# A change to a kernel

A Trainium2 kernel in raw Bass. Each change is traced through the code before it is run; then its result is given, and at the end why.

## The inputs

From the reference program:

~~~python
kernel_name = 'mk_early_fusion_d1_tok_img768_r4_7f7ecd'
~~~

The reference program's inputs, by name, type and shape:

~~~text
x: float32 [16, 3, 224, 224]
txt: float32 [16, 512, 192]
L0_tok_W: float32 [192, 768]
L0_tok_b: float32 [192]
L0_attn_W_in: float32 [192, 902]
L0_attn_conv_w: float32 [512, 4]
L0_attn_conv_b: float32 [512]
L0_attn_dt_bias: float32 [6]
L0_attn_A_log: float32 [6]
L0_attn_D: float32 [6]
L0_attn_norm_w: float32 [384]
L0_attn_W_out: float32 [384, 192]
L0_ffn_Ws: float32 [192, 9]
L0_ffn_bs: float32 [9]
L0_ffn_W1: float32 [9, 192, 768]
L0_ffn_b1: float32 [9, 768]
L0_ffn_W2: float32 [9, 768, 192]
L0_ffn_b2: float32 [9, 192]
~~~

## The kernel

This version passes the check below. Parts that the changes do not touch are left out, as marked.

~~~python
import numpy as np
from contextlib import ExitStack
import concourse.bass as bass
from concourse import mybir
TIMES = 16
N_PATCH = 196
N_TEXT = 512
POSITIONS = N_PATCH + N_TEXT
D = 192
DK0 = 128
DK1 = D - DK0
P = 128
POS_TILE = P // TIMES
GT = 3
GROUPS = -(-POSITIONS // (POS_TILE * GT))
TILES = GROUPS * GT
TOKENS = POSITIONS * TIMES
ROWS = TILES * P
D_INNER = 384
HEADS = 6
HEADDIM = 64
D_STATE = 64
PIX = 768
EXPERTS = 9
D_FF = 768
FCH = D_FF // P
SLOT_TILES = TOKENS // P + EXPERTS
# ... lines 28 to 30 left out
X_SCALE = 2.0 ** 10
PK = 2 * D
E_ROWS = DK1 + 2
class Group:
    def __init__(self, j, r, cycle=2):
        self.j, self.r, self.cycle = j, r, cycle
        self.par = r % 2
    @property
    def n(self):
        return self.j * self.cycle + self.r
    def shift(self, d):
        q = self.r + d
        return Group(self.j + q // self.cycle, q % self.cycle, self.cycle)
# ... lines 44 to 49 left out
class Chain:
    def __init__(self, eng, sem, n, per):
        self.eng, self.sem, self.n, self.per, self.k = eng, sem, n, per, 0
    def step(self, ins):
        self.k += 1
        ins.then_inc(self.sem, 1)
    def sync(self):
        at_least(self.eng, self.sem, self.n * self.per + self.k)
    def link(self, ins):
        self.step(ins)
        self.sync()
    def done(self):
        assert self.k == self.per, (self.k, self.per)
def build_kernel(nc, x, txt, tok_W, tok_b, W_in, conv_w, conv_b, dt_bias, A_log, D_skip, norm_w, W_out,
                 Ws, bs, W1, b1, W2, b2, out):
    f32, bf16, f16, i32 = mybir.dt.float32, mybir.dt.bfloat16, mybir.dt.float16, mybir.dt.int32
    ALU, ACT, AX = mybir.AluOpType, mybir.ActivationFunctionType, mybir.AxisListType
    h_rows = nc.dram_tensor("h_rows", (ROWS, D), f32).ap()
# ... lines 68 to 71 left out
    with ctx:
# ... lines 73 to 83 left out
        ones = sb("ones", [P, P])
# ... lines 85 to 92 left out
        magnitude, magnitude_all, bits, scale, inverse = [sb(n, [P, 4]) for n in
                                                          ("magnitude", "magnitude_all", "bits", "scale", "inverse")]
        inv_h, inv_out, g_scale, neg_inv_out, inv_logit, inv_in, inv_in2 = [
            sb(n, [P, 1]) for n in ("inv_h", "inv_out", "g_scale", "neg_inv_out", "inv_logit", "inv_in", "inv_in2")]
        sizes, sizes2 = sb("sizes", [P, EXPERTS + 1]), sb("sizes2", [P, EXPERTS + 1])
        g_scale_row = sb("g_scale_row", [2, P], f16)
# ... lines 99 to 116 left out
        b1_in, b1_hi, b1_lo = sb("b1_in", [P, B1C]), sb("b1_hi", [P, B1C], f16), sb("b1_lo", [P, B1C], f16)
        B2P = EXPERTS * D // B2R
        b2_in, b2_hi, b2_lo = sb("b2_in", [B2P, B2R]), sb("b2_hi", [B2P, B2R], f16), sb("b2_lo", [B2P, B2R], f16)
        HALF = 8 * 224
        RB = 2 * 3 * 14
        ET = N_PATCH // 2
# ... lines 123 to 137 left out
        arena = sb("arena", [P, ARENA])
        stage = arena[:, 0:STAGE]
        XTW = RB * 14
        XT = [[arena[:, STAGE + (2 * r + u) * XTW:STAGE + (2 * r + u + 1) * XTW] for u in range(2)] for r in range(2)]
        patch_WT = arena[:, STAGE + 4 * XTW:STAGE + 4 * XTW + 6 * D].rearrange("p (c i d) -> p c i d", c=3, i=2)
        class Area:
            def __init__(self, at=0):
                self.at = at
            def take(self, size, parts=P):
                a = arena[0:parts, self.at:self.at + size]
                self.at += size
                assert self.at <= ARENA, self.at
                return a
        ar = Area(STAGE)
        k3 = lambda ap, w: ap.rearrange("p (k w) -> p k w", w=w)
        h_in = [k3(ar.take(GT * D), D) for _ in range(2)]
        xn32 = k3(ar.take(GT * D), D)
        xn_h = k3(ar.take(GT * D).bitcast(f16), PK)
        xAC = ar.take(GT * P).bitcast(f16).rearrange("p (a k t) -> p a k t", a=2, k=GT)
        xDD = ar.take(GT * P // 2).bitcast(f16).rearrange("p (k t) -> p k t", k=GT)
        xE = ar.take(GT * P // 2).bitcast(f16).rearrange("p (k t) -> p k t", k=GT)
        zs = [k3(ar.take(GT * D_INNER), D_INNER) for _ in range(2)]
        xs = [k3(ar.take(GT * D_INNER), D_INNER) for _ in range(2)]
        Bs = [ar.take(GT * P, D_STATE) for _ in range(2)]
        Cs = [ar.take(GT * P, D_STATE) for _ in range(2)]
        rows_flat = [ar.take(GT * ROW_W) for _ in range(2)]
        rows = [k3(r, ROW_W) for r in rows_flat]
        rows_h = [k3(r.bitcast(f16), 2 * ROW_W) for r in rows_flat]
        n32 = k3(ar.take(GT * D), D)
        nAC = ar.take(GT * P).bitcast(f16).rearrange("p (a k t) -> p a k t", a=2, k=GT)
        nD = ar.take(GT * P // 2).bitcast(f16).rearrange("p (k t) -> p k t", k=GT)
        nE = ar.take(GT * P // 2).bitcast(f16).rearrange("p (k t) -> p k t", k=GT)
        decay_in = ar.take(GT * HEADS * TIMES)
        decay = ar.take(GT * HEADS * TIMES)
        G_m = k3(ar.take(GT * P), P)
        M_all = ar.take(GT * HEADS * P).rearrange("p (k h t) -> p k h t", k=GT, h=HEADS)
# ... lines 174 to 203 left out
        seg0, count, before, total_e, tiles_e, tile_end, slot0 = [rt.take(EXPERTS) for _ in range(7)]
# ... lines 205 to 208 left out
        SL = SLOT_TILES
        sums, = [rt.take(2 * SL)]
        row_f, empty, time_f, past = rt.take(SL), rt.take(SL), rt.take(SL), rt.take(SL * EXPERTS).rearrange("p (i e) -> p i e", e=EXPERTS)
# ... lines 212 to 230 left out
        ps = ctx.enter_context(nc.psum_tensor("ps", [P, 8, 512], f32))
# ... lines 232 to 236 left out
        ld_b = sem("ld_b")
        mx_v = sem("mx_v")
        mx_done = sem("mx_done")
        sc_v = sem("sc_v")
        sc_g = sem("sc_g")
        cv_hi = sem("cv_hi")
        cv_lo = sem("cv_lo")
        bias_v = sem("bias_v")
        ld_pix = sems("ld_pix", 2)
        txt_copied = sem("txt_copied")
        pad_zeroed = sem("pad_zeroed")
# ... lines 248 to 255 left out
        pix_ev_a = sem("pix_ev_a")
        pix_ev_v = sem("pix_ev_v")
        emb_mm = sem("emb_mm")
        emb_v = sem("emb_v")
        st_emb = sems("st_emb", 2)
# ... lines 261 to 324 left out
        two_mm = sem("two_mm")
        mix_c = sem("mix_c")
        mix_done = sem("mix_done")
        block = ctx.enter_context(nc.Block())
# ... lines 329 to 335 stand in the diff
        MX_FIRST, MX_V = 8, 13
        SC_ROUTER, SC_ALL = 18, 29
        DT_LINKS = 9 + LOG1P_TERMS - 1
        RT_COUNT, RT_SLOT = 16, 35
        SM_LINKS = 8
        WP_BANKS = ((0, 5), (5, 5), (10, 4))
        T2_BANK = (2, 3, 4)
        Y_BANK = (7, 6, 7)
        O_BANK, O_COL = (1, 1, 0), (0, D, 0)
        def pix_move(group, u, q, w0, nw_):
            src = ps[:, 1 + 3 * u + q, 0:nw_ * RB].rearrange("p (w r) -> p w r", r=RB)
            dst = XT[group.par][u].rearrange("p (r w) -> p w r", w=14)[:, w0:w0 + nw_]
            return dst, src
        def valid(group, total=GROUPS):
            n = group.n
            return not isinstance(n, int) or 0 <= n < total
        LOOP0, LOOP1 = 6, 28
        SLOT_LOOP0, SLOT_LOOP1 = 4, 92
        def pipeline(eng, step, first=-1, loop0=LOOP0, loop1=LOOP1, last=GROUPS + 3, cycle=2):
            for n in range(first, loop0):
                step(Group(n // cycle, n % cycle, cycle))
            with eng.Fori(loop0 // cycle, loop1 // cycle) as j:
                for r in range(cycle):
# ... lines 359 to 365 stand in the diff
                between()
# ... lines 367 to 375 stand in the diff
            pipeline(eng, step, -2, SLOT_LOOP0, SLOT_LOOP1, SLOT_TILES + 1, 4)
        def slot_valid(group):
            return valid(group, SLOT_TILES)
        def form_M(eng, k):
            g = G_m[:, k, :].rearrange("p (n j) -> p n j", j=TIMES).unsqueeze(1).to_broadcast([P, HEADS, POS_TILE, TIMES])
            d = decay.rearrange("p (k h j) -> p k h j", k=GT, h=HEADS)[:, k].unsqueeze(2).to_broadcast([P, HEADS, POS_TILE, TIMES])
            return eng.tensor_tensor(M_all[:, k].rearrange("p h (n j) -> p h n j", j=TIMES), g, d, ALU.mult)
        @block.sync
        def _(sp):
            sp.dma_start(patch_W, tok_W.rearrange("(a p) k -> p a k", a=2)).then_inc(ld_pw, 16)
            sp.dma_start(pix[0], x_blocks[0:RB, 0:HALF]).then_inc(ld_pix[0], 16)
            sp.dma_start(pix[1], x_blocks[0:RB, HALF:2 * HALF]).then_inc(ld_pix[1], 16)
            def load_pix(group):
                for u in range(2):
# ... lines 390 to 393 left out
                    sp.dma_start(pix[u], x_blocks[bass.ds(row0, RB), u * HALF:(u + 1) * HALF]).then_inc(ld_pix[u], 16)
            def load_stage(e):
                one = lambda ap: ap[bass.ds(e, 1)].rearrange("a p f -> p (a f)") if len(ap.shape) == 3 else ap[bass.ds(e, 1)]
                sp.dma_start(stage[:, 0:D_FF], one(W1[:, 0:DK0, :])).then_inc(ld_stage, 16)
                for i in range(2):
                    sp.dma_start(stage[i * DK1:(i + 1) * DK1, D_FF:2 * D_FF], one(W1[:, DK0:D, :])).then_inc(ld_stage, 16)
# ... lines 400 to 403 left out
            def patch_step(s):
# ... lines 405 to 407 left out
                if valid(prv, 8):
                    for b in range(2):
                        entry = prv.n * 2 + b
                        if not isinstance(entry, int):
                            entry = sp.snap(entry)
                        at_least(sp, emb_v, 2 * prv.n + b + 1)
                        sp.dma_start(emb_rows[:, bass.ds(entry, 1)], hp[b].unsqueeze(1)).then_inc(st_emb[b], 16)
                e = s.shift(1).n
                if not isinstance(e, int):
# ... lines 417 to 427 stand in the diff
                    row0 = sp.snap(row0)
                return dst, row0, s
            def load_h(group):
                dst, row0, s = load_rows(h_in[group.par], group, ld_h)
                at_least(sp, x32_done, group.n - 1)
                sp.dma_start(dst, h_rows[bass.ds(row0, GT * P), :].rearrange("(k p) d -> p k d", p=P)).then_inc(ld_h[group.par], 16)
            def load_res(group):
                dst, row0, s = load_rows(rows[group.par][:, :, D:2 * D], group, ld_res)
                at_least(sp, st_rows[group.par], 16 * group.j)
                sp.dma_start(dst, h_rows[bass.ds(row0, GT * P), :].rearrange("(k p) d -> p k d", p=P)).then_inc(ld_res[group.par], 16)
            def store_rows(group):
# ... lines 439 to 442 left out
                sp.dma_start(ffn_rows[bass.ds(row0, GT * P), :].rearrange("(k p) d -> p k d", p=P), rows[group.par]).then_inc(st_rows[group.par], 16)
            def step(group):
                if valid(group.shift(2)):
                    load_h(group.shift(2))
                if valid(group.shift(-3)):
                    store_rows(group.shift(-3))
                if valid(group.shift(-1)):
                    load_res(group.shift(-1))
                e = split_of(group)
                if e is not None:
                    if e + 1 < EXPERTS:
                        sp.wait_ge(cv_hi, e + 1)
                        sp.wait_ge(cv_lo, e + 1)
                        load_stage(e + 1)
                if e == 1:
                    sp.wait_ge(bias_v, 4)
                    for r, (one, two) in enumerate(((b1_hi, b2_hi), (b1_lo, b2_lo))):
                        sp.dma_start(b1_rows[r].rearrange("(p c) -> p c", c=B1C), one[:, :]).then_inc(st_b, 16)
                        sp.dma_start(b2_rows[r].rearrange("(p c) -> p c", c=B2R), two[:, :]).then_inc(st_b, 16)
# ... lines 462 to 468 stand in the diff
        @block.gpsimd
        def _(pool):
            pool.memset(zeros, 0.0).then_inc(prep_g, 1)
            pool.memset(ident[:, :], 0.0).then_inc(prep_g, 1)
# ... lines 473 to 480 left out
            pool.dma_start(h_rows[TOKENS:ROWS, :].rearrange("(p a) d -> p (a d)", p=96),
                           zeros[0:96, :]).then_inc(pad_zeroed, 16)
            blocks = [[-TIMES, POS_TILE], [0, TIMES]]
            up_blocks = [[TIMES, POS_TILE], [0, TIMES]]
            pool.affine_select(out=later[:, :], in_=later[:, :], compare_op=ALU.is_gt, fill=0.0, base=0,
# ... lines 486 to 488 left out
            pool.wait_ge(prep_g, 9)
            pool.affine_select(out=later[:, :], in_=later[:, :], compare_op=ALU.is_ge, fill=0.0, base=TIMES - 1,
                               pattern=up_blocks, channel_multiplier=-1).then_inc(prep_g, 1)
            pool.affine_select(out=causal[:, :], in_=causal[:, :], compare_op=ALU.is_ge, fill=0.0, base=0,
# ... lines 493 to 506 stand in the diff
                settle(pool, settled_g)
                neg, shift, mean = {id(rs1): (neg1, shift1, mv1), id(rs2): (neg2, shift2, mv2), id(rsy): (None, None, None)}[id(dst)]
                tmp = {id(rs1): var1, id(rs2): var2, id(rsy): ms}[id(dst)]
                ch.link(pool.tensor_scalar(tmp, src, scale / times ** 2, EPS / times ** 2, ALU.mult, ALU.add))
# ... lines 511 to 520 left out
            def step(group):
                nxt, prv, pp = group.shift(1), group.shift(-1), group.shift(-2)
                if valid(prv):
                    at_least(pool, dec_done, prv.n + 1)
                    at_least(pool, Gm_done, prv.n + 1)
                    at_least(pool, y_mm, 3 * prv.n)
                    form_M(pool, 1).then_inc(M_g, 1)
                if valid(nxt):
                    at_least(pool, x32_done, nxt.n)
                if valid(nxt):
                    power(mv1.rearrange("p (k s) -> p s k", s=2)[:, 1, :], rs1, ln1_p, nxt, 1.0, ln1_c, 6 * (nxt.n + 1), X_SCALE)
                if valid(prv):
                    form_M(pool, 2).then_inc(M_g, 1)
                if valid(nxt):
                    at_least(pool, xhi_done, nxt.n + 1)
                    lo_parts(xn_h, xn32).then_inc(xlo_done, 1)
                if valid(pp):
                    at_least(pool, n32_done, pp.n)
                if valid(pp):
                    power(mv2.rearrange("p (k s) -> p s k", s=2)[:, 1, :], rs2, ln2_p, pp, 1.0, ln2_c, 6 * (pp.n + 1), X_SCALE)
                if valid(pp):
                    at_least(pool, nhi_done, pp.n + 1)
                    lo_parts(rows_h[pp.par], n32).then_inc(nlo_done, 1)
                if valid(prv):
                    power(ssq, rsy, rsy_c, prv, 1.0 / D_INNER, sq_done, 3 * (prv.n + 1))
                if valid(group):
                    at_least(pool, silu_done, 4 * group.n + 3)
                    at_least(pool, y1_done, 3 * group.n)
                    for k in range(GT):
                        ins = pool.tensor_tensor(
                            xD[:, k, :].rearrange("p (h e) -> p h e", h=HEADS),
# ... lines 552 to 557 stand in the diff
            pool.iota(iota_q, [[1, P]], base=0, channel_multiplier=0, allow_small_or_imprecise_dtypes=True).then_inc(rt_g, 1)
            pool.iota(iota_i, [[1, SL]], base=0, channel_multiplier=0, allow_small_or_imprecise_dtypes=True).then_inc(rt_g, 1)
            pool.iota(iota_i16, [[1, SL]], base=0, channel_multiplier=0, allow_small_or_imprecise_dtypes=True).then_inc(rt_g, 1)
            pool.iota(row_p1, [[1, 1]], base=1, channel_multiplier=1, allow_small_or_imprecise_dtypes=True).then_inc(rt_g, 1)
            pool.memset(earlier_rows[:, :], 1.0).then_inc(rt_g, 1)
            pool.wait_ge(rt_g, 5)
            pool.affine_select(out=earlier_rows[:, :], in_=earlier_rows[:, :], compare_op=ALU.is_gt, fill=0.0, base=0,
# ... lines 565 to 575 left out
            def scatter(t):
# ... lines 577 to 582 left out
                pool.indirect_dma_start(out_rows, bass.IndirectOffsetOnAxis(ap=ids_out[:, t.r:t.r + 1], axis=0),
                                        mixed[t.par], None,
                                        bounds_check=TOKENS - 1, oob_is_err=False).then_inc(f_out[t.r], 16)
# ... lines 586 to 592 left out
        def _(act):
# ... lines 594 to 609 left out
            act.dma_start(bs_in[:, :], bs.rearrange("(a c) -> a c", a=1)).then_inc(ld_w, 16)
            act.dma_start(nw, norm_w.rearrange("(c p) -> p c", p=P), allow_slow_non_contiguous=True).then_inc(ld_w, 16)
            act.dma_start(b1_in[:, :], b1.rearrange("e f -> (e f)").rearrange("(p c) -> p c", c=B1C)).then_inc(ld_b, 16)
            act.dma_start(b2_in[:, :], b2.rearrange("e f -> (e f)").rearrange("(p c) -> p c", c=B2R)).then_inc(ld_b, 16)
# ... lines 614 to 619 stand in the diff
                    act.dma_start(WsE[DK1 + r:DK1 + r + 1, :], bs_h[:, r * EXPERTS:(r + 1) * EXPERTS]).then_inc(ld_w, 16)
            def patch_step(s):
                if valid(s, 8):
# ... lines 623 to 630 stand in the diff
                def tanh(q):
                    if not valid(group):
                        return
                    at_least(act, proj_mm, 4 * group.n + q + 1)
# ... lines 635 to 639 left out
                    if q < 3:
                        act.activation(zs[par][:, q, :], ps[:, b, 0:384], ACT.Tanh, scale=inv_in[:, 0:1])
                        act.activation(xs[par][:, q, :], ps[:, b + 1, 0:384], ACT.Tanh, scale=inv_in[:, 0:1]).then_inc(th_done, 1)
                    else:
                        act.activation(Bs[par], ps[0:D_STATE, b, 0:384], ACT.Tanh, scale=inv_in[0:D_STATE, 0:1])
                        act.activation(Cs[par], ps[0:D_STATE, b + 1, 0:384], ACT.Tanh, scale=inv_in[0:D_STATE, 0:1]).then_inc(th_done, 1)
# ... lines 646 to 653 left out
                def move_y(k):
# ... lines 655 to 659 left out
                    act.activation(yT[:, k, :], ps[:, T2_BANK[k], 0:384], ACT.Copy).then_inc(t2_ev, 1)
                def move_split(AC, DD, E, sem_):
                    act.activation(AC, ps[:, 0, 0:384].bitcast(f16).rearrange("p (a k t) -> p a k t", a=2, k=GT), ACT.Copy).then_inc(sem_, 1)
                    src = ps[:, 1, 0:192].bitcast(f16).rearrange("p (k t) -> p k t", k=GT)
                    act.activation(DD, src, ACT.Copy).then_inc(sem_, 1)
                    act.activation(E[0:DK1], src[0:DK1], ACT.Copy).then_inc(sem_, 1)
# ... lines 666 to 670 left out
                if valid(prv):
# ... lines 672 to 674 left out
                    act.activation(decay, ps[:, 6, 0:GT * HEADS * TIMES], ACT.Exp).then_inc(E_done, 1)
                tanh(1)
                square(0)
                if valid(nxt):
# ... lines 679 to 681 left out
                    for k in range(GT):
                        last = act.activation(xn32[:, k, :], h_in[nxt.par][:, k, :], ACT.Identity, scale=rs1[:, k:k + 1], bias=shift1[:, k:k + 1])
                    last.then_inc(x32_done, 1)
                    at_least(act, x32_done, nxt.n + 1)
                    act.activation(xn_h[:, :, 0:D], xn32, ACT.Copy).then_inc(xhi_done, 1)
                if valid(p3):
                    at_least(act, lg_read, p3.n + 1)
                    act.activation(le_, ld_, ACT.Exp, scale=inv_logit[:, 0:1]).then_inc(sm_exp, 1)
# ... lines 690 to 700 left out
                if valid(pp):
                    at_least(act, ln2_p, 4 * (pp.n + 1))
                    at_least(act, nlo_done, pp.n)
                    for k in range(GT):
                        last = act.activation(n32[:, k, :], rows[pp.par][:, k, D:2 * D], ACT.Identity, scale=rs2[:, k:k + 1], bias=shift2[:, k:k + 1])
                    last.then_inc(n32_done, 1)
                    at_least(act, n32_done, pp.n + 1)
                    act.activation(rows_h[pp.par][:, :, 0:D], n32, ACT.Copy).then_inc(nhi_done, 1)
# ... lines 709 to 712 left out
                if e is not None:
                    act.wait_ge(ld_stage, 64 * (EXPERTS + e + 1))
                    act.wait_ge(sc_v, SC_ALL)
                    act.activation(W1A[:, e, :], stage[:, 0:D_FF], ACT.Identity, scale=scale[:, 2:3])
                    act.activation(W1D[:, e, :], stage[:, D_FF:2 * D_FF], ACT.Identity, scale=scale[:, 2:3])
                    act.activation(W2hi[:, e].rearrange("p c d -> p (c d)"), stage[:, 2 * D_FF:STAGE], ACT.Identity, scale=scale[:, 3:4]).then_inc(cv_hi, 1)
            pipeline(act, step)
            act.wait_ge(rt_g, 4)
            with act.Fori(0, TILES // HOT) as j:
# ... lines 722 to 724 left out
                act.activation(at_i[:, ks, 1, :], at_i[:, ks, 1, :], ACT.Identity, scale=row_p1).then_inc(hot_p, 1)
            act.wait_ge(rt_slots, 1)
            act.activation(sums, ps[:, 0, 0:2 * SL], ACT.Copy).then_inc(rt_a, 1)
            def slot_step(t):
                if slot_valid(t):
                    at_least(act, hid_mm, t.n + 1)
                    for i, bank in enumerate((3, 1)):
                        at_least(act, lo_done[i], t.n)
                        act.activation(g32[i].rearrange("p (b f) -> p b f", b=2), ps[:, bank:bank + 2, 0:384], ACT.Gelu, scale=inv_h[:, 0:1]).then_inc(gelu_done[i], 1)
                        at_least(act, gelu_done[i], t.n + 1)
                        at_least(act, two_mm, t.n - 1)
                        act.activation(g_hi[i][t.par], g32[i], ACT.Identity, scale=g_scale[:, 0:1]).then_inc(hi_done[i], 1)
            slot_pipeline(act, slot_step)
        @block.vector
        def _(dve):
            def cut(group):
                for u in range(2):
                    at_least(dve, ld_pix[u], 16 * (group.n + 1))
                    at_least(dve, pix_T, 2 * group.n + u - 1)
                    dve.tensor_copy(pix_by_patch[u].rearrange("p (w i j) -> p w i j", i=8, j=16),
                                    pix[u].rearrange("p (i w j) -> p w i j", i=8, j=16)).then_inc(pix_cut, 1)
                    if not isinstance(group.n, int) or group.n > 0:
                        move_pixels(group.shift(-1), u)
# ... lines 748 to 756 stand in the diff
            for n, bank in enumerate((0, 7, 4)):
                dve.tensor_copy(patch_WT[:, n], ps[:, bank, 0:2 * D].rearrange("p (i d) -> p i d", i=2)).then_inc(prep_v, 1)
            ch.k = 3
            def set_scales(cols, links):
                c = Chain(dve, sc_v, 0, 0)
                c.k = links
                c.link(dve.tensor_scalar(magnitude_all[:, cols], magnitude_all[:, cols], 2.0 ** -20, 2.0 ** 60, ALU.max, ALU.min))
                c.link(dve.tensor_scalar(bits[:, cols].bitcast(i32), magnitude_all[:, cols].bitcast(i32), 0x7f800000, None, ALU.bitwise_and))
                c.step(dve.tensor_scalar(scale[:, cols].bitcast(i32), bits[:, cols].bitcast(i32), -1.0, float(268 << 23), ALU.mult, ALU.add))
                c.link(dve.tensor_scalar(inverse[:, cols], bits[:, cols], 2.0 ** -14, None, ALU.mult))
                return c
            def between():
# ... lines 769 to 785 left out
                mx = Chain(dve, mx_v, 0, 0)
                def largest(dst, src):
                    return dve.tensor_reduce(dst, src, AX.X, ALU.max, apply_absolute_value=True)
                mx.step(largest(magnitude[:, 0:1], ws_in[:, :]))
                mx.step(largest(sizes[:, 0:1], Wa))
                mx.step(largest(sizes[:, 1:2], Wb))
                mx.step(dve.memset(sizes[:, 2:4], 0.0))
                mx.sync()
                mx.step(largest(sizes[0:1, 2:3], in_bias))
                mx.link(largest(sizes[0:1, 3:4], bs_in[:, :]))
# ... lines 796 to 801 stand in the diff
                sc.step(dve.tensor_scalar(inv_logit[:, :], inverse[:, 0:1], 1.0 / X_SCALE, None, ALU.mult))
                sc.link(dve.tensor_scalar(inv_in[:, :], inverse[:, 1:2], 1.0 / X_SCALE, None, ALU.mult))
                sc.link(dve.tensor_tensor(inv_in2[:, :], inv_in[:, :], inv_in[:, :], ALU.mult))
                sc.step(dve.tensor_scalar(causal_s[:, :], causal[:, :], inv_in2[:, :], None, ALU.mult))
                for src_a, src_b, bias, bias_hl, by, (A, B, DD, E) in (
# ... lines 807 to 813 left out
                    dve.scalar_tensor_tensor(bias_hl[1], bias, by[0:1], bias_hl[0], ALU.mult, ALU.subtract).then_inc(bias_v, 1)
                assert sc.k == SC_ROUTER, sc.k
            def patch_step(s):
# ... lines 817 to 822 left out
                if valid(prv, 8):
                    if not valid(prv.shift(-1)):
                        dve.wait_ge(ld_tb, 16)
                    for b in range(2):
                        at_least(dve, emb_mm, 2 * prv.n + b + 1)
                        at_least(dve, st_emb[b], 16 * prv.n)
                        dve.tensor_tensor(hp[b], ps[0:ET, 7 * b, 0:2 * D].rearrange("p (f d) -> p f d", f=2),
                                          tok_b_bc[0:ET, :].unsqueeze(1).to_broadcast([ET, 2, D]), ALU.add).then_inc(emb_v, 1)
# ... lines 831 to 863 stand in the diff
                e3 = lambda t: t.rearrange("p (k e) -> p k e", k=GT)
                bc = lambda t: t.unsqueeze(2).to_broadcast([P, GT, EXPERTS])
                cd = Chain(dve, dt_c, group.n, DT_LINKS)
                def silu(q):
# ... lines 868 to 871 left out
                    if q < 3:
# ... lines 873 to 877 left out
                        dve.scalar_tensor_tensor(xs[par][:, q, :], xs[par][:, q, :], 1.0, ps[:, b + 1, 0:384], ALU.add, ALU.mult).then_inc(silu_done, 1)
                    else:
                        dve.scalar_tensor_tensor(Bs[par], Bs[par], 1.0, ps[0:D_STATE, b, 0:384], ALU.add, ALU.mult)
                        dve.scalar_tensor_tensor(Cs[par], Cs[par], 1.0, ps[0:D_STATE, b + 1, 0:384], ALU.add, ALU.mult).then_inc(silu_done, 1)
                def y_tile(k):
# ... lines 883 to 889 left out
                    dve.tensor_tensor(y[:, k, :], ps[:, Y_BANK[k], 0:384], xD[:, k, :], ALU.add).then_inc(y1_done, 1)
                    at_least(dve, y1_done, 3 * prv.n + k + 1)
                    dve.scalar_tensor_tensor(y[:, k, :], y[:, k, :], inv_in2[:, 0:1], zs[prv.par][:, k, :], ALU.mult, ALU.mult).then_inc(y2_done, 1)
# ... lines 893 to 902 left out
                if valid(prv):
                    at_least(dve, E_done, prv.n + 1)
                    dve.tensor_tensor(decay.rearrange("p (s j) -> p s j", j=TIMES), decay.rearrange("p (s j) -> p s j", j=TIMES),
                                      dts.unsqueeze(2).to_broadcast([P, SH, TIMES]), ALU.mult).then_inc(dec_done, 1)
# ... lines 907 to 924 left out
                if valid(pp):
                    at_least(dve, rsy_c, 2 * (pp.n + 1))
                    at_least(dve, ld_res[pp.par], 16 * (pp.j + 1))
                    for k in range(GT):
                        at_least(dve, o_mm, 3 * pp.n + max(k + 1, 2))
                        dve.scalar_tensor_tensor(rows[pp.par][:, k, D:2 * D], ps[:, O_BANK[k], O_COL[k]:O_COL[k] + D], rsy[:, k:k + 1],
                                                 rows[pp.par][:, k, D:2 * D], ALU.mult, ALU.add).then_inc(h2_done, 1)
# ... lines 932 to 990 left out
                if sm_on:
                    cs.sync()
                    cs.done()
                    dve.scalar_tensor_tensor(rows[p3.par][:, :, 2 * D:ROW_W].rearrange("p k a -> p (k a)"), r_now, 0.5, pmax,
                                             ALU.is_gt, ALU.mult).then_inc(row_done, 1)
                if dt_on:
# ... lines 997 to 1007 left out
                    dve.tensor_tensor(decay_in.rearrange("p (s j) -> p s j", j=TIMES),
                                      a_.unsqueeze(2).to_broadcast([P, SH, TIMES]),
                                      causal16[:, :].unsqueeze(1).to_broadcast([P, SH, TIMES]), ALU.mult).then_inc(dec_in_done, 1)
                if valid(group):
                    at_least(dve, G_mm, group.n + 1)
                    at_least(dve, M_v, group.n)
# ... lines 1014 to 1019 stand in the diff
                    s1, s2 = scale[:, 2:3], scale[:, 3:4]
                    dve.scalar_tensor_tensor(W1B[:, e, :], stage[:, 0:D_FF], s1, W1A[:, e, :], ALU.mult, ALU.subtract)
                    dve.scalar_tensor_tensor(W1E[0:DK1, e, :], stage[0:DK1, D_FF:2 * D_FF], s1[0:DK1], W1D[0:DK1, e, :], ALU.mult, ALU.subtract)
                    dve.scalar_tensor_tensor(W2lo[:, e].rearrange("p c d -> p (c d)"), stage[:, 2 * D_FF:STAGE], s2,
                                             W2hi[:, e].rearrange("p c d -> p (c d)"), ALU.mult, ALU.subtract).then_inc(cv_lo, 1)
# ... lines 1025 to 1065 left out
            with dve.Fori(0, TILES // HOT) as j:
                k0 = dve.snap(j * HOT)
                ks = bass.ds(k0, HOT)
                dve.tensor_tensor(at_i[:, ks, 1, :], iota_i16.unsqueeze(1).to_broadcast([P, HOT, SL]),
                                  slot_i[:, ks].unsqueeze(2).to_broadcast([P, HOT, SL]), ALU.is_equal).then_inc(hot_i, 1)
# ... lines 1071 to 1073 left out
                dve.tensor_tensor(at_i[:, ks, 0, :], at_i[:, ks, 1, :], iota_i16[:, ks].unsqueeze(2).to_broadcast([P, HOT, SL]), ALU.mult).then_inc(hot_k, 1)
# ... lines 1075 to 1080 left out
            rc.link(dve.tensor_scalar(empty, sums[:, SL:2 * SL], 0.5, float(ROWS), ALU.is_lt, ALU.mult))
            rc.link(dve.scalar_tensor_tensor(row_f, sums[:, 0:SL], float(P), sums[:, SL:2 * SL], ALU.mult, ALU.add))
            rc.link(dve.scalar_tensor_tensor(row_f, row_f, -1.0, empty, ALU.add, ALU.add))
            rc.link(dve.tensor_copy(row_ids, row_f))
            rc.link(dve.tensor_scalar(row_tmp, row_ids, TIMES - 1, None, ALU.bitwise_and))
# ... lines 1086 to 1091 stand in the diff
            for b in range(2):
                last = dve.memset(fE[b][DK1:E_ROWS, :], X_SCALE)
            last.then_inc(rt_done, 1)
            def slot_step(t):
                nxt, prv = t.shift(1), t.shift(-1)
# ... lines 1097 to 1102 left out
                if slot_valid(prv):
# ... lines 1104 to 1115 left out
                    dve.scalar_tensor_tensor(mixed[prv.par], o[:, D:2 * D], wo, mixed[prv.par], ALU.mult, ALU.add).then_inc(mix_done, 1)
                if slot_valid(t):
                    for i in range(2):
                        at_least(dve, hi_done[i], t.n + 1)
                        at_least(dve, two_mm, t.n - 1)
                        dve.scalar_tensor_tensor(g_lo[i][t.par], g32[i], g_scale[:, 0:1], g_hi[i][t.par], ALU.mult, ALU.subtract).then_inc(lo_done[i], 1)
            slot_pipeline(dve, slot_step)
        @block.tensor
        def _(pe):
# ... lines 1125 to 1127 left out
            for c, bank in enumerate((0, 7, 4)):
                for i in range(2):
                    for a in range(2):
                        last = nc.tensor.transpose(ps[:, bank, i * D + a * 96:i * D + (a + 1) * 96], pw[:, a, i, :, c], ident[0:96, 0:96])
            last.then_inc(prep_pe, 1)
            def patch_step(s):
                prv = s.shift(-1)
                if valid(s, 8):
                    for u in range(2):
# ... lines 1137 to 1141 left out
                        for q, (w0, nw_) in enumerate(WP_BANKS):
                            for w in range(nw_):
                                last = nc.tensor.transpose(ps[:, 1 + 3 * u + q, w * RB:(w + 1) * RB], pix_by_patch[u][:, (w0 + w) * P:(w0 + w + 1) * P], ident[0:RB, 0:RB])
                        last.then_inc(pix_T, 1)
                if valid(prv, 8):
                    at_least(pe, pix_ev_a, 2 * (prv.n + 1))
                    at_least(pe, pix_ev_v, 2 * (prv.n + 1))
                    for b in range(2):
                        at_least(pe, emb_v, 2 * (prv.n - 1) + b + 1)
                        for f in range(2):
                            for m in range(6):
                                c, u = m // 2, m % 2
                                col = (b * 3 + c) * N_PATCH + f * ET
                                last = nc.tensor.matmul(ps[0:ET, 7 * b, f * D:(f + 1) * D], XT[prv.par][u][:, col:col + ET], patch_WT[:, c, u, :],
                                                        start=(m == 0), stop=(m == 5))
                        last.then_inc(emb_mm, 1)
# ... lines 1158 to 1161 left out
            def step(group):
                nxt, prv, pp, p3 = group.shift(1), group.shift(-1), group.shift(-2), group.shift(-3)
                par = group.par
                def split_T(src, sem_):
                    AC, DD = ps[:, 0, :].bitcast(f16), ps[:, 1, :].bitcast(f16)
                    for k in range(GT):
                        nc.tensor.transpose(AC[:, k * P:(k + 1) * P], src[:, k, 0:DK0], ident_h[:, :])
                        nc.tensor.transpose(AC[:, (GT + k) * P:(GT + k + 1) * P], src[:, k, D + DK1:PK], ident_h[:, :])
                        last = nc.tensor.transpose(DD[:, k * P:(k + 1) * P], src[:, k, DK0:D + DK1], ident_h[:, :])
                    last.then_inc(sem_, 1)
                def proj(group, q):
# ... lines 1173 to 1181 left out
                    for m, (T, W, n) in enumerate(((xAC[:, 0], WiA, P), (xAC[:, 0], WiB, P), (xAC[:, 1], WiA, P), (xDD, WiD, P), (xE, WiE, E_ROWS))):
                        if q < 3:
                            for i, (c0, c1) in enumerate(((0, 384), (384, PROJ))):
                                last = nc.tensor.matmul(ps[:, b + i, 0:c1 - c0], T[0:n, q], W[0:n, c0:c1], start=m == 0, stop=m == 4)
                        else:
                            for i in range(2):
                                c0 = PROJ + i * D_STATE
                                last = nc.tensor.matmul(ps[0:D_STATE, b + i, 0:384], W[0:n, c0:c0 + D_STATE], T[0:n].rearrange("p k t -> p (k t)"),
                                                        start=m == 0, stop=m == 4)
                    last.then_inc(proj_mm, 1)
                def y_tile(k):
# ... lines 1193 to 1204 left out
                    for h in range(HEADS):
                        last = nc.tensor.matmul(ps[:, Y_BANK[k], h * HEADDIM:(h + 1) * HEADDIM], M_all[:, k, h, :],
# ... lines 1207 to 1216 left out
                if valid(p3):
                    at_least(pe, t3_ev, 3 * (p3.n + 1))
                    for k in range(GT):
                        o = ps[:, 0, 384 + k * EXPERTS:384 + (k + 1) * EXPERTS]
                        for m, (T, W) in enumerate(((nAC[:, 0, k], WsA[:, :]), (nAC[:, 0, k], WsB[:, :]), (nAC[:, 1, k], WsA[:, :]),
                                                    (nD[:, k], WsD[:, :]), (nE[0:E_ROWS, k], WsE[0:E_ROWS, :]))):
                            last = nc.tensor.matmul(o, T, W, start=m == 0, stop=m == 4)
                    last.then_inc(lg_mm, 1)
                if valid(pp):
                    for k in range(GT):
                        at_least(pe, t2_ev, 3 * pp.n + k + 1)
                        for c in range(3):
                            last = nc.tensor.matmul(ps[:, O_BANK[k], O_COL[k]:O_COL[k] + D], yT[:, k, c * P:(c + 1) * P], Wo[:, c, :],
# ... lines 1230 to 1246 left out
                if valid(prv):
                    at_least(pe, t2_ev, 3 * prv.n)
                    for k in range(GT):
# ... lines 1250 to 1253 left out
                        for c in range(3):
                            last = nc.tensor.transpose(ps[:, T2_BANK[k], c * P:(c + 1) * P], y[:, k, c * P:(c + 1) * P], ident[:, :])
# ... lines 1256 to 1258 left out
                if valid(group):
                    at_least(pe, silu_done, 4 * (group.n + 1))
                    for k in range(GT):
                        last = nc.tensor.matmul(ps[:, 7, k * P:(k + 1) * P], Bs[par][:, k * P:(k + 1) * P], Cs[par][:, k * P:(k + 1) * P],
# ... lines 1263 to 1297 left out
            def slot_step(t):
                nxt, prv = t.shift(1), t.shift(-1)
                if slot_valid(t):
                    e = load_expert(t)
                    at_least(pe, fx_ev, t.n + 1)
                    T = fT[t.par]
                    at_least(pe, gelu_done[0], t.n)
                    at_least(pe, gelu_done[1], t.n)
                    for c in range(FCH):
                        for m, (W, n, r) in enumerate(((W1A, P, T[:, 0:P]), (W1A, P, T[:, P:2 * P]), (W1B, P, T[:, 0:P]),
                                                       (W1D, P, T[:, 2 * P:3 * P]), (W1E, E_ROWS, fE[t.par][0:E_ROWS, :]))):
                            for i, bank in ((1, 1), (0, 3)):
                                o = ps[:, bank + c // 3, (c % 3) * P:(c % 3 + 1) * P]
                                lhs = W[0:n, 0, c * P:(c + 1) * P] if i else W[0:n, bass.ds(e, 1), c * P:(c + 1) * P]
                                last = nc.tensor.matmul(o, lhs, r, start=m == 0, stop=m == 4)
# ... lines 1313 to 1315 left out
                if slot_valid(nxt):
# ... lines 1317 to 1319 left out
                    for i, col in enumerate((0, D + DK1, DK0)):
                        last = nc.tensor.transpose(fx[:, i * P:(i + 1) * P], tok_h[nxt.r][:, col:col + P], ident_h[:, :])
                    last.then_inc(fx_mm, 1)
                if slot_valid(prv):
                    at_least(pe, mix_done, prv.n - 1)
                    for i in (1, 0):
# ... lines 1326 to 1328 left out
                        for c in range(FCH):
                            hi, lo = g_hi[i][prv.par][:, c * P:(c + 1) * P], g_lo[i][prv.par][:, c * P:(c + 1) * P]
# ... lines 1331 to 1334 left out
                        last = nc.tensor.matmul(o, g_scale_row[:, :], b2h[:, 0, :] if i else b2h[:, bass.ds(ep, 1), :], start=False, stop=True)
# ... lines 1336 to 1358 left out
~~~

## The check

Each version is built for the chip and then run in the instruction-level simulator with its race detector on. The run must end, and the outputs must be finite and agree with the reference within bounds. A version can fail by a data race, a semaphore race, a deadlock, NaN or inf, wrong values, a read of memory that it has not written, or a refusal by the build. The simulator fills memory that was never written with NaN and refuses most reads of bytes that still belong to an earlier tile. The race detector takes semaphore waits and drains, with what follows from them, as order. Queue order serves between TensorE's matmuls and transposes, except in the row-tile case below; on another engine it does not order a compute instruction's write after an earlier compute instruction's read, whatever the distance. It also counts as data races, when nothing orders them, two engines on one PSUM bank and 32-partition quadrant, reads included; two matmuls from different row tiles of one tiling mode into one bank and quadrant; and two Pool instructions in which different Q7 cores both read or both write the same 16 partitions, the cores being counted from each operand's start partition. A wait on an engine's compute instruction covers its earlier compute instructions. Most reads of SBUF or PSUM bytes last written under another tensor's name are refused, padding included.

## Change 1, to the kernel above

~~~diff
--- before.py
+++ after.py
@@ -329,7 +329,7 @@
         def pair(q):
             return 2 + 2 * (q % 2)
         x_blocks = x.rearrange("b c (h i) w -> (b c h) (i w)", i=16)
-        emb_rows = h_rows[0:N_PATCH * TIMES, :].rearrange("(f p b) d -> p b f d", f=2, b=TIMES)
+        emb_rows = h_rows[N_TEXT * TIMES:TOKENS, :].rearrange("(f p b) d -> p b f d", f=2, b=TIMES)
         out_rows = out.rearrange("b n d -> (b n) d")
         N_SMALL_LOADS = 21
         PREP_V = 17
@@ -359,7 +359,7 @@
                     step(Group(j, r, cycle))
             for n in range(loop1, last):
                 step(Group(n // cycle, n % cycle, cycle))
-        def patch_pipeline(eng, step, between=None):
+        def patch_pipeline(eng, step, between=None, later_on=None):
             step(Group(0, 0))
             step(Group(0, 1))
             if between:
@@ -367,9 +367,12 @@
             with eng.Fori(1, 3) as j:
                 step(Group(j, 0))
                 step(Group(j, 1))
-            for n in range(6, 9):
-                step(Group(n // 2, n % 2))
-        SPLIT_AT = [-1, 0, 1, 2, 3, 4, 5, LOOP1, LOOP1 + 1]
+            step(Group(3, 0))
+            if later_on:
+                later_on()
+            step(Group(3, 1))
+            step(Group(4, 0))
+        SPLIT_AT = [0, 1, 2, 3, 4, 5, LOOP1, LOOP1 + 1, LOOP1 + 2]
         def split_of(group):
             return SPLIT_AT.index(group.n) if isinstance(group.n, int) and group.n in SPLIT_AT else None
         def slot_pipeline(eng, step):
@@ -417,11 +420,6 @@
                     e = sp.snap(e)
                 at_least(sp, mx_done, s.n + 1)
                 load_stage(e if not isinstance(e, int) or e < EXPERTS else 0)
-            patch_pipeline(sp, patch_step)
-            sp.wait_ge(pad_zeroed, 16)
-            sp.wait_ge(st_emb[0], 16 * 8)
-            sp.wait_ge(st_emb[1], 16 * 8)
-            sp.wait_ge(txt_copied, 16)
             def load_rows(dst, group, s):
                 row0 = group.n * (GT * P)
                 if not isinstance(row0, int):
@@ -462,7 +460,13 @@
                     sp.wait_ge(st_b, 64)
                     sp.dma_start(W1E[DK1:E_ROWS, :, :].rearrange("a e f -> a (e f)"), b1_rows).then_inc(ld_experts, 16)
                     sp.dma_start(b2h[:, :, :].rearrange("a e f -> a (e f)"), b2_rows).then_inc(ld_experts, 16)
-            load_h(Group(0, 0))
+            def first_rows():
+                sp.wait_ge(txt_copied, 16)
+                load_h(Group(0, 0))
+            patch_pipeline(sp, patch_step, None, first_rows)
+            sp.wait_ge(pad_zeroed, 16)
+            sp.wait_ge(st_emb[0], 16 * 8)
+            sp.wait_ge(st_emb[1], 16 * 8)
             pipeline(sp, step)
             for r in range(4):
                 sp.wait_ge(f_out[r], 16 * ((SLOT_TILES - r + 3) // 4))
@@ -493,14 +497,12 @@
                                pattern=blocks, channel_multiplier=1).then_inc(prep_g, 1)
             pool.iota(iota9p9[:, :], [[1, EXPERTS]], base=9, channel_multiplier=0,
                       allow_small_or_imprecise_dtypes=True).then_inc(prep_g, 1)
-            pool.wait_ge(ld_pix[1], 16)
-            pool.dma_start(h_rows[N_PATCH * TIMES:TOKENS, :].rearrange("(n b) d -> n b d", b=TIMES),
+            pool.wait_ge(ld_pix[1], 16 * 3)
+            pool.dma_start(h_rows[0:N_TEXT * TIMES, :].rearrange("(n b) d -> n b d", b=TIMES),
                            txt.rearrange("b n d -> n b d")).then_inc(txt_copied, 16)
             RMAX = bass.bass_isa.ReduceOp.max
             pool.wait_ge(mx_v, MX_FIRST)
             pool.partition_all_reduce(magnitude_all[:, 0:2], magnitude[:, 0:2], P, RMAX).then_inc(sc_g, 1)
-            pool.wait_ge(mx_v, MX_V)
-            pool.partition_all_reduce(magnitude_all[:, 2:4], magnitude[:, 2:4], P, RMAX).then_inc(sc_g, 1)
             def power(src, dst, sem_, group, scale, ready, count, times=1.0):
                 ch = Chain(pool, sem_, group.n, 2 if dst is rsy else 4)
                 at_least(pool, ready, count)
@@ -552,6 +554,9 @@
                             xs[group.par][:, k, :].rearrange("p (h e) -> p h e", h=HEADS),
                             D_bc[:, :].unsqueeze(2).to_broadcast([P, HEADS, HEADDIM]), ALU.mult)
                     ins.then_inc(xD_done, 1)
+                if isinstance(group.n, int) and group.n == -1:
+                    pool.wait_ge(mx_v, MX_V)
+                    pool.partition_all_reduce(magnitude_all[:, 2:4], magnitude[:, 2:4], P, RMAX).then_inc(sc_g, 1)
             pipeline(pool, step)
             pool.wait_ge(st_rows[0], 16 * (GROUPS // 2))
             pool.wait_ge(st_rows[1], 16 * (GROUPS // 2))
@@ -614,6 +619,7 @@
             def between():
                 act.wait_ge(ld_w, 16 * N_SMALL_LOADS)
                 act.activation(neg_A[:, :], small_in[:, 0:6], ACT.Exp).then_inc(prep_a, 1)
+            def later_on():
                 act.wait_ge(bias_v, 2)
                 for r in range(2):
                     act.dma_start(WiE[DK1 + r:DK1 + r + 1, :], in_bias_h[:, r, :]).then_inc(ld_w, 16)
@@ -623,8 +629,10 @@
                     for u in range(2):
                         act.wait_ge(pix_T, s.n * 2 + u + 1)
                         at_least(act, emb_mm, 2 * (s.n - 1))
-                        act.activation(*pix_move(s, u, 0, *WP_BANKS[0]), ACT.Copy).then_inc(pix_ev_a, 1)
-            patch_pipeline(act, patch_step, between)
+                        for q in (0, 1):
+                            last = act.activation(*pix_move(s, u, q, *WP_BANKS[q]), ACT.Copy)
+                        last.then_inc(pix_ev_a, 1)
+            patch_pipeline(act, patch_step, between, later_on)
             def step(group):
                 nxt, prv, pp, p3 = group.shift(1), group.shift(-1), group.shift(-2), group.shift(-3)
                 par = group.par
@@ -748,9 +756,7 @@
             def move_pixels(group, u):
                 at_least(dve, pix_T, group.n * 2 + u + 1)
                 at_least(dve, emb_mm, 2 * (group.n - 1))
-                for q in (1, 2):
-                    last = dve.tensor_copy(*pix_move(group, u, q, *WP_BANKS[q]))
-                last.then_inc(pix_ev_v, 1)
+                dve.tensor_copy(*pix_move(group, u, 2, *WP_BANKS[2])).then_inc(pix_ev_v, 1)
             ch = Chain(dve, prep_v, 0, 0)
             cut(Group(0, 0))
             dve.wait_ge(prep_pe, 1)
@@ -796,6 +802,8 @@
                 mx.step(dve.tensor_reduce(magnitude[:, 1:2], sizes[:, 0:3], AX.X, ALU.max))
                 mx.step(dve.tensor_tensor(magnitude[:, 0:1], magnitude[:, 0:1], sizes[:, 3:4], ALU.max))
                 assert mx.k == MX_FIRST, mx.k
+                mx.sync()
+            def split_small():
                 dve.wait_ge(sc_g, 1)
                 sc = set_scales(slice(0, 2), 0)
                 s0, s1 = scale[:, 0:1], scale[:, 1:2]
@@ -831,33 +839,34 @@
                 at_least(dve, ld_stage, 64 * (s.n + 1))
                 dve.tensor_reduce(sizes[:, bass.ds(s.n, 1)], stage[:, 0:2 * D_FF], AX.X, ALU.max, apply_absolute_value=True)
                 dve.tensor_reduce(sizes2[:, bass.ds(s.n, 1)], stage[:, 2 * D_FF:STAGE], AX.X, ALU.max, apply_absolute_value=True).then_inc(mx_done, 1)
-            patch_pipeline(dve, patch_step, between)
-            dve.wait_ge(ld_b, 32)
-            dve.wait_ge(mx_done, EXPERTS)
-            mx = Chain(dve, mx_v, 0, 0)
-            mx.k = MX_FIRST
-            dve.wait_ge(sc_v, SC_ROUTER)
-            mx.step(dve.memset(sizes2[:, EXPERTS:EXPERTS + 1], 0.0))
-            mx.link(dve.tensor_reduce(sizes[:, EXPERTS:EXPERTS + 1], b1_in[:, :], AX.X, ALU.max, apply_absolute_value=True))
-            mx.link(dve.tensor_reduce(sizes2[0:B2P, EXPERTS:EXPERTS + 1], b2_in[:, :], AX.X, ALU.max, apply_absolute_value=True))
-            mx.step(dve.tensor_reduce(magnitude[:, 2:3], sizes[:, :], AX.X, ALU.max))
-            mx.step(dve.tensor_reduce(magnitude[:, 3:4], sizes2[:, :], AX.X, ALU.max))
-            assert mx.k == MX_V, mx.k
-            dve.wait_ge(sc_g, 2)
-            sc = set_scales(slice(2, 4), SC_ROUTER)
-            sc.step(dve.tensor_scalar(inv_h[:, :], inverse[:, 2:3], 1.0 / X_SCALE, None, ALU.mult))
-            sc.link(dve.tensor_scalar(g_scale[:, :], scale[:, 2:3], 2.0 ** -7, 2.0 ** 15, ALU.mult, ALU.min))
-            sc.link(dve.tensor_scalar(g_scale[:, :], g_scale[:, :], 2.0 ** -14, None, ALU.max))
-            sc.step(dve.tensor_scalar(g_scale_row[:, :], ones[0:2, :], g_scale[0:2, :], None, ALU.mult))
-            sc.link(dve.reciprocal(inv_out[:, :], g_scale[:, :]))
-            sc.link(dve.tensor_scalar(inv_out[:, :], inv_out[:, :], inverse[:, 3:4], None, ALU.mult))
-            sc.step(dve.tensor_scalar(neg_inv_out[:, :], inv_out[:, :], -1.0, None, ALU.mult))
-            assert sc.k == SC_ALL, sc.k
-            for src, hi, lo, by, n in ((b1_in, b1_hi, b1_lo, scale[:, 2:3], P), (b2_in, b2_hi, b2_lo, scale[:, 3:4], B2P)):
-                sc.link(dve.tensor_scalar(hi[:, :], src[:, :], by[0:n], None, ALU.mult))
-                dve.scalar_tensor_tensor(lo[:, :], src[:, :], by[0:n], hi[:, :], ALU.mult, ALU.subtract).then_inc(bias_v, 1)
+            patch_pipeline(dve, patch_step, between, split_small)
             dve.memset(xE[DK1:E_ROWS], X_SCALE)
             dve.memset(nE[DK1:E_ROWS], X_SCALE).then_inc(prep_v, 1)
+            def expert_scales():
+                dve.wait_ge(ld_b, 32)
+                dve.wait_ge(mx_done, EXPERTS)
+                mx = Chain(dve, mx_v, 0, 0)
+                mx.k = MX_FIRST
+                dve.wait_ge(sc_v, SC_ROUTER)
+                mx.step(dve.memset(sizes2[:, EXPERTS:EXPERTS + 1], 0.0))
+                mx.link(dve.tensor_reduce(sizes[:, EXPERTS:EXPERTS + 1], b1_in[:, :], AX.X, ALU.max, apply_absolute_value=True))
+                mx.link(dve.tensor_reduce(sizes2[0:B2P, EXPERTS:EXPERTS + 1], b2_in[:, :], AX.X, ALU.max, apply_absolute_value=True))
+                mx.step(dve.tensor_reduce(magnitude[:, 2:3], sizes[:, :], AX.X, ALU.max))
+                mx.step(dve.tensor_reduce(magnitude[:, 3:4], sizes2[:, :], AX.X, ALU.max))
+                assert mx.k == MX_V, mx.k
+                dve.wait_ge(sc_g, 2)
+                sc = set_scales(slice(2, 4), SC_ROUTER)
+                sc.step(dve.tensor_scalar(inv_h[:, :], inverse[:, 2:3], 1.0 / X_SCALE, None, ALU.mult))
+                sc.link(dve.tensor_scalar(g_scale[:, :], scale[:, 2:3], 2.0 ** -7, 2.0 ** 15, ALU.mult, ALU.min))
+                sc.link(dve.tensor_scalar(g_scale[:, :], g_scale[:, :], 2.0 ** -14, None, ALU.max))
+                sc.step(dve.tensor_scalar(g_scale_row[:, :], ones[0:2, :], g_scale[0:2, :], None, ALU.mult))
+                sc.link(dve.reciprocal(inv_out[:, :], g_scale[:, :]))
+                sc.link(dve.tensor_scalar(inv_out[:, :], inv_out[:, :], inverse[:, 3:4], None, ALU.mult))
+                sc.step(dve.tensor_scalar(neg_inv_out[:, :], inv_out[:, :], -1.0, None, ALU.mult))
+                assert sc.k == SC_ALL, sc.k
+                for src, hi, lo, by, n in ((b1_in, b1_hi, b1_lo, scale[:, 2:3], P), (b2_in, b2_hi, b2_lo, scale[:, 3:4], B2P)):
+                    sc.link(dve.tensor_scalar(hi[:, :], src[:, :], by[0:n], None, ALU.mult))
+                    dve.scalar_tensor_tensor(lo[:, :], src[:, :], by[0:n], hi[:, :], ALU.mult, ALU.subtract).then_inc(bias_v, 1)
             def step(group):
                 nxt, prv, pp, p3 = group.shift(1), group.shift(-1), group.shift(-2), group.shift(-3)
                 par = group.par
@@ -1014,6 +1023,8 @@
                     at_least(dve, M_g, 2 * group.n)
                     dve.tensor_tensor(G_m, ps[:, 7, 0:384].rearrange("p (k t) -> p k t", k=GT),
                                       causal_s[:, :].unsqueeze(1).to_broadcast([P, GT, P]), ALU.mult).then_inc(Gm_done, 1)
+                if isinstance(group.n, int) and group.n == -1:
+                    expert_scales()
                 e = split_of(group)
                 if e is not None:
                     dve.wait_ge(cv_hi, e + 1)
@@ -1086,6 +1097,10 @@
             rc.link(dve.tensor_copy(time_f, row_tmp))
             rc.link(dve.tensor_scalar(row_tmp, row_ids, 4, None, ALU.logical_shift_right))
             rc.link(dve.tensor_copy(row_f, row_tmp))
+            rc.step(dve.tensor_scalar(empty, row_f, N_TEXT - 0.5, -float(POSITIONS), ALU.is_gt, ALU.mult))
+            rc.link(dve.tensor_scalar(sums[:, 0:SL], row_f, POSITIONS - 0.5, float(POSITIONS), ALU.is_gt, ALU.mult))
+            rc.link(dve.scalar_tensor_tensor(empty, empty, float(N_PATCH), sums[:, 0:SL], ALU.add, ALU.add))
+            rc.link(dve.tensor_tensor(row_f, row_f, empty, ALU.add))
             rc.link(dve.scalar_tensor_tensor(row_f, time_f, float(POSITIONS), row_f, ALU.mult, ALU.add))
             dve.tensor_copy(out_ids, row_f).then_inc(rt_done, 1)
             dve.wait_ge(rt_done, 1)
~~~

### Trace

1. The diff, hunk by hunk.
   - `emb_rows` moves from `h_rows` rows 0..3135 to rows 8192..11327.
   - `patch_pipeline` gains `later_on`, run between the steps n=6 and n=7. `SPLIT_AT` shifts by one group.
   - SP loses the block of `patch_pipeline` plus four waits. It comes back later, with `first_rows` (wait `txt_copied`, then `load_h(Group(0, 0))`) as `later_on`.
   - Pool's text copy goes to rows 0..8191 and waits for `ld_pix[1]` at 48. The second `partition_all_reduce` moves to the end of Pool's step -1.
   - ACT's bias part moves to `later_on`. ACT takes pixel banks q=0,1 and DVE keeps q=2.
   - DVE: `split_small` runs at `later_on`, and `expert_scales` runs in step -1.
   - The `out_ids` arithmetic gets four more chained instructions.

2. Row order. 512·16 = 8192 text rows come first, then 196·16 = 3136 patch rows, ending at TOKENS = 11328; pad rows run to 90·128 = 11520. Both views have matching shapes. Position blocks are 16 rows each and the masks use blocks of TIMES, so the mixing stays inside a position. The order of positions does not alter it in the printed lines.

3. Output ids. `empty` becomes (row > 511.5)·(-708), `sums` becomes (row > 707.5)·708, and their sum plus 196 is added to `row_f`. Position 0 goes to 196 and 511 to 707. Position 512 goes to 0 and 707 to 195. An empty slot gives row id 11519, so time 15 and position 719, which becomes 915; 15·708+915 = 11535 exceeds TOKENS-1 = 11327, so it stays out of bounds. Is a pending write read early? The first is an `rc.step`, and the next `rc.link` waits for both before `scalar_tensor_tensor(empty, empty, float(N_PATCH), sums...)`. The earlier readers of `empty` and `sums` printed here are themselves links. This part is sound as printed.

4. Pixel moves. ACT writes columns of w=0..9 from banks 1+3u and 2+3u with one increment of `pix_ev_a` per u. DVE writes w=10..13 from bank 3+3u with one increment of `pix_ev_v`. PE waits for `2 * (prv.n + 1)` on each, which matches 2 per group. No two engines share a bank there, and the columns written are disjoint.

5. Scales. DVE's `between` ends with `mx.sync()` at 8; Pool waits `MX_FIRST` and raises `sc_g` to 1. `split_small` waits for 1 after DVE's step n=6. ACT's `later_on` waits for `bias_v` 2, which `split_small` raises without needing ACT's next step. In step -1 DVE's `expert_scales` raises `mx_v` to 13, and Pool, at the end of its step -1, then raises `sc_g` to 2. Pool's earlier work in that step needs `ln1_c`; the DVE lines producing it are left out, so whether they precede `expert_scales` in the step body is not shown, though the call stands near the end of that body. At e=0, group 0, ACT waits `SC_ALL` and DVE waits `cv_hi` 1; both follow step -1. No wait cycle appears in these lines.

6. The early load. In the old order `load_h(Group(0, 0))` followed `st_emb` at 128 on both buffers, hence all embedding matmuls. The removed waits before it are thus `pad_zeroed`, `st_emb[0]` and `st_emb[1]`; only `txt_copied` remains. On the DRAM side, group 0 reads rows 0..383, all text, so `txt_copied` covers the source. What about the destination in SBUF?

7. The addresses. `ar = Area(STAGE)` and `h_in` is its first take: `h_in[0]` is arena columns STAGE..STAGE+575, and `h_in[1]` STAGE+576..STAGE+1151. XTW = RB·14 = 84·14 = 1176, and `XT[0][0]` is `arena[:, STAGE + 0:STAGE + 1176]`. So `h_in[0]` lies wholly within `XT[0][0]`, in the same tensor, on all 128 partitions. It is the buffer of even patch groups with u=0.

8. Who uses `XT[0][0]` last? The patch groups are n=0..7 (`valid(s, 8)`), and par = r % 2, so n=6 (Group(3,0)) uses `XT[0]`. ACT writes it in its step 6, DVE writes its part in `move_pixels` for group 6, and PE reads it in its step 7, where prv.n = 6: `nc.tensor.matmul(ps[0:ET, 7 * b, ...], XT[prv.par][u][:, col:col + ET], ...)`. Columns for b=0, c=0, f=0 are 0..97, inside the loaded 576. Those reads end with `emb_mm` 13 and 14.

9. What has SP waited for when it issues the load? SP's step n=6 has prv.n = 5, so it waits `emb_v` for 2·5+b+1 = 11 and 12, then `mx_done` for 7. First and middle trips for comparison: step 1 waits `emb_v` 1, 2; step 4 waits 7, 8. Then `first_rows` waits `txt_copied` 16 and issues. `at_least(sp, x32_done, group.n - 1)` is for -1 and orders nothing. `load_rows` is printed in full and contains no wait.

10. Does any of these reach `emb_mm` 13? `emb_v` 12 follows `emb_mm` 12, group 5's matmuls. `mx_done` 7 comes from DVE's step 6 reduction, which at most follows DVE's cut of group 7 with its own part of group 6's move, the embedding addition for group 5 and the stage load. `txt_copied` needs `ld_pix[1]` at 48, which is group 2's pixels. The left-out SP lines 405-407 stand at the head of `patch_step`; at step 6 they could close this only by waiting for group 6's embeddings, but the visible wait on those is `at_least(sp, emb_v, 2 * prv.n + b + 1)` in step 7, after the load. Group 6's matmuls stand on PE behind step 7's transposes, so no earlier signal implies them.

11. Hence the DMA write into `h_in[0]` is unordered against PE's read of `XT[0][0]` for group 6, and ACT's writes there are not shown as ordered either. The Trainium skill's DMA page says the ordering an author has is a completion semaphore waited on before issue; SP's issue position orders nothing against PE. Could the 6.3 MB text copy make the load late in practice? That is timing, not a wait, and the detector does not count timing. If the load lands early, the embeddings are corrupt, or ACT overwrites the loaded rows.

12. Remaining: `dve.memset(xE...)` lands in the `XT[1][0]` range, but it follows DVE's step 8, which waits `emb_mm` 16. That closes.

13. Ranking: no certain stall or build refusal precedes the patch phase's end. The overlap of `h_in[0]` with `XT[0][0]` is unordered on every schedule, and any wrong values would follow from it. The forecast is a data race in SBUF, between SP's first row load and the patch work of group 6.

Verdict before the run: it fails with a data race (chance of passing: 6 in 100).

### Result

The version failed with a data race.

~~~text
RaceCondition: Single-core race (core 0)
WRITE(arena) without proper synchronization with prior op READ(arena) which is PE instruction #381, but this WRITE is only synchronized with PE instructions through #352. The current op is SDMA packets on HWDGE queue of SP (qSPDynamicHW) engines 0,1,2,3,4,5,6,7,8,9,10,11,12,13,14,15 (#61 on engine 0).
Prior Instruction I-4996 :  PE Matmult wait:S[emb_v]>=11 out=[dt.float32@ps_set:[[4096, 98], [1, 192]]] in=[dt.float32@arena_set+7392:[[23948, 128], [1, 192]], dt.float32@arena_set+2688:[[23948, 128], [1, 98]]] start_tensor_calc=True stop_tensor_calc=False tile_size=(128, 128) tile_position=(0, 0) 
Current Instruction I-226 :  SP DMACopy wait:S[txt_copied]>=16 out=[dt.float32@arena_set+2688:[[23948, 128], [192, 3], [1, 192]]] in=[dt.float32@h_rows_set:[[192, 128], [24576, 3], [1, 192]]] queue=qSPDynamicHW mode=Copy oob_is_err=True cce_op=AluOpType.bypass single_packet=False ant_dge_precooked=True  update:S[ld_h0]+=16
~~~

## Trying a fix

Steps 7 to 11 found it: I-226 is `load_h(Group(0, 0))`, waiting only for `txt_copied`; I-4996, PE instruction 381, is a group 6 matmul reading `XT[0][0]` at the same arena offset, 2688. The load must follow `emb_mm` 14.

~~~diff
--- before.py
+++ after.py
@@ -463,4 +463,5 @@
             def first_rows():
                 sp.wait_ge(txt_copied, 16)
+                sp.wait_ge(emb_mm, 2 * 7)
                 load_h(Group(0, 0))
             patch_pipeline(sp, patch_step, None, first_rows)
~~~

`emb_mm` 14 follows all group 6 matmuls, and through `pix_ev_a` and `pix_ev_v` both engines' writes of that buffer. The matmuls need `emb_v` 11 and 12, already waited for by SP, so no cycle shows unless a left-out line ties them to SP's step 7. A second race could hide where later arena writes once relied on the full embedding stores; the printed chains through DVE's step 8 make that less likely. Chance of passing: 80 in 100.

The patched version passed the check.

The patched version passed, so the wait on `emb_mm` brought no stall and showed no second race; it was not run on a chip. It cures the fault. The load gives up any overlap with group 6's matmuls but still precedes step 7's embedding stores. "must follow `emb_mm` 14": 13 is enough, as b=1 reads from column 588, past 575. "waiting only for `txt_copied`": SP had also waited `emb_v` 12.

## Why change 1 failed

The deciding rule comes from the check and the addresses: a DMA write into bytes that another engine reads needs a chain of waits from the last reader to the load's issue. Before the change, `load_h` stood after the `st_emb` waits for 16·8, which covered every embedding matmul.

A chip could be harmed too (not run): by the Trainium skill's DMA page, a DMA's semaphore wait happens on the issuing sequencer before dispatch, so no wait held this load back from group 6's matmuls. An early load would corrupt `XT` or itself be overwritten.

The trace in hindsight. The forecast was right. Steps 7 to 9 decided it: the shared columns, group 6 as the last even user, and SP's waits stopping at `emb_v` 12. They hold when recounted: 84·14 = 1176, and `emb_mm` 13 and 14 for group 6. Of these two only 13 stands for reads inside `h_in[0]`, since the b=1 matmuls start at column 2·3·98 = 588.

Step 6 lists too few removed waits: the load also moved ahead of those in SP's own steps 7 and 8, among them `emb_v` 13, which would have ordered it. It also says that only `txt_copied` remains, while step 9 rightly counts `emb_v` 11 and 12 and `mx_done` 7. The rule that step 11 cites is about one DMA after another; here the load has to follow PE's matmuls.

The result settles the doubt of step 10 about the left-out head of SP's `patch_step`: nothing there ordered the load. Step 5 left open the unseen order around `ln1_c`; the patched version keeps those lines, and it passes. ACT's own writes of group 6 against the load, in step 11, are not named by the message. That second conflict is likely, and the added wait orders it as well, because PE waits for `pix_ev_a` 14 before those matmuls.

To carry over. When a load is moved ahead of the waits that ended an earlier phase, compute its destination range in any arena shared with that phase, and check that the waits before the load, directly or through a chain, cover the last reads and the last writes of those columns.
